# A change to a kernel

A Trainium2 kernel in raw Bass. Each change is traced through the code before it is run; then its result is given, and at the end why.

## The inputs

The reference program's inputs, by name, type and shape:

~~~text
x: float32 [32, 128, 512]
itok_B_0_7: int32 [32]
itok_B_0_8: int32 [32]
condB_tauraws: float32 [32]
cond_256: float32 [32, 128]
condB_bn2: float32 [32]
cond_1024: float32 [32, 512]
condB_zX: float32 [32]
condB_zY: float32 [32]
condB_zR: float32 [32]
L0_cond_weight: float32 [8, 512, 512]
L0_cond_bias: float32 [8, 512]
L1_cond_W1: float32 [10, 512, 128]
L1_cond_b1: float32 [10, 128]
L1_cond_W2: float32 [10, 128, 512]
L1_cond_b2: float32 [10, 512]
L1_cond_gamma: float32 [10, 512]
L1_cond_beta: float32 [10, 512]
L2_cond_tau_ctx: float32 []
L2_cond_Wg: float32 [512, 1024]
L2_cond_bg: float32 [512]
L2_cond_Wn1: float32 [128, 512]
L2_cond_bn1: float32 [128]
L2_cond_Wsoma: float32 [512, 512]
L2_cond_bsoma: float32 [512]
L2_cond_Wtemp: float32 [512, 512]
L2_cond_btemp: float32 [512]
L2_cond_Wout: float32 [512, 512]
L2_cond_gamma: float32 [512]
L2_cond_beta: float32 [512]
~~~

## The kernel

This version passes the check below. Parts that the changes do not touch are left out, as marked.

~~~python
import concourse.bass as bass
from concourse import mybir
from contextlib import ExitStack
def cond_resid_kernel(nc, x, xt, subject, language, tau, wn2, bn2, blend, zx, zy, zr, l0_w, l0_b,
                      l1_w1, l1_b1, l1_w2, l1_b2, l1_gamma, l1_beta, tau_ctx, wg, cols, wn1,
                      wsoma, wtemp, wout, l2_gamma, l2_beta, out):
    f32, f32r, bf16, i32 = mybir.dt.float32, mybir.dt.float32r, mybir.dt.bfloat16, mybir.dt.int32
    ALU, ACT, AX = mybir.AluOpType, mybir.ActivationFunctionType, mybir.AxisListType
    P = 128
    NB, T, C = x.shape
    NP = NB // 2
    NS = l0_w.shape[0]
    NL, _, H1 = l1_w1.shape
# ... lines 14 to 18 left out
    NK = T // Q
# ... lines 20 to 26 left out
    assert T == P and D == QUAD and C == 512 and H1 == P and HN == P and NL <= QUAD and NS <= QUAD and NB % 2 == 0
    with ExitStack() as ctx:
# ... lines 29 to 53 left out
        zt = sb("zt", [P, NB, 4])
# ... lines 55 to 59 left out
        scal = sb("scal", [P, 2])
        b2_t = b0_t
        ids_sb = sb("ids_sb", [1, 2, NB], i32)
        n_work = 0
        plan = {}
        for name, width in (("u", NG * C), ("acc", CC * W2), ("soma", CC * W2), ("prod", 2 * C), ("nb", C), ("x3", C), ("before", C), ("after", C),
                            ("h1T", W2), ("m", W2),
                            ("tg", 2 * W2), ("mn", 2 * D), ("small", 32), ("x2b", 4 * C),
                            ("xs", 2 * C), ("xT", C), ("actT", C), ("xb", C), ("X2", CC * W2)):
            plan[name] = (n_work, width)
            n_work += width
        work = sb("work", [P, n_work])
        def buf(name):
            o, w = plan[name]
            return work[:, o:o + w]
        u = buf("u").rearrange("p (s c) -> p s c", s=NG)
        x2b = buf("x2b").rearrange("p (h r c) -> p h r c", h=2, r=2)
        acc_q = buf("acc").rearrange("p (a r t) -> p a r t", a=CC, r=2)
        prod = buf("prod").rearrange("p (n c) -> p n c", n=2)
        tn = prod
        temp_q = buf("prod").rearrange("p (r a t) -> p r a t", r=2, a=CC)
        gate = buf("prod").rearrange("p (a t) -> p a t", a=CC)
        soma = buf("soma").rearrange("p (a t) -> p a t", a=CC)
# ... lines 83 to 94 stand in the diff
        xb = buf("xb")
        g_q = buf("X2").rearrange("p (a r t) -> p a r t", a=CC, r=2)
        sm = buf("small")
        st_a, mv_a, rs_a = sm[:, 0:6], sm[:, 8:10], sm[:, 12:14]
        st_c, mv_c, rs_c = sm[:, 16:22], sm[:, 24:26], sm[:, 28:30]
        xh = sb("xh", [P, 2, CC, T], f32r)
        x2h = sb("x2h", [P, 2, CC, W2], f32r)
        th = sb("th", [P, 2, CC, 2, T], f32r)
        sgh = th
        gh = sb("gh", [P, 2, C], f32r)
        amath = sb("amath", [P, 2, C], f32r)
        ms = sb("ms", [P, 2, T], f32r)
        msh = amath[:, 0, 0:W2]
        prep = [0]
        def scratch(width, dt=f32):
            v = work[:, prep[0]:prep[0] + width]
            prep[0] += width
            assert prep[0] <= plan["small"][0]
            return v.bitcast(dt) if dt is not f32 else v
        raw = scratch(2 * CC * C).rearrange("p (s a c) -> p s a c", s=2, a=CC)
        early = scratch(2 * C)
        lnat, lnat2 = scratch(D + 2), scratch(D + 2)
        zraw = scratch(3 * NB).rearrange("p (z b) -> p z b", z=3)
# ... lines 118 to 134 left out
        RING = bank[4:6]
# ... lines 136 to 147 left out
        ids_loaded = sem("ids_loaded")
        iota_ready = sem("iota_ready")
        pool_done = sem("pool_done")
        dchain = sem("dve_step_done")
        achain = sem("act_step_done")
        expo_ready = sem("expo_ready")
        raw_decay = sem("raw_decay")
        blend_turned = sem("blend_turned")
        blend_soft = sem("blend_soft")
        blend_back = sem("blend_back")
        blend_shift = sem("blend_shift")
        blend_exp = sem("blend_exp")
        blend_copied = sem("blend_copied")
        vj_hi = sem("vj_hi")
        vj_lo = sem("vj_lo")
        zt_ready = sem("zt_ready")
        names = """x_loaded_0 x_loaded_1 xT_loaded w0_loaded w1_loaded w2_loaded gamma_loaded beta_loaded out_stored
            b0_loaded b1_loaded b2_loaded xb0_ready xb2_ready
            xhi_ready xlo_ready w0hi_ready w0lo_ready l0_done x1_ready x1T_turned x1T_ready h_done h_ready
            l1_done y_ready st1_ready mv1_ready ve1_ready rs1_ready t1_ready xb_ready x2_ready
            x2T_turned x2hi_ready x2lo_ready x2T_ready x2b_ready
            h1_done h1_ready mod_done mt_ready m_ready msh_ready ms_ready mn_turned mn_ready
            z2_done z2_summed wg_done tg_ready gT_ready g_turned ghi_ready glo_ready
# ... lines 171 to 177 stand in the diff
        def past(p, n):
            return p >= n
        STEPS = range(-8, NP + 1)
        MATRICES = [(wg[C:2 * C], wg_r[:, :, CC:2 * CC], 1.0), (wg[0:C], wg_r[:, :, 0:CC], 1.0),
                    (wsoma, wsoma_r, 1.0), (wtemp, wtemp_r, 1.0), (wout, wout_r, 0.5)]
        N_CONST = 9
        N_CONST2 = 3
        N_POOL = 3 + 2
        ADDS = [0] * (NT + 1)
        for n in range(NT):
            ADDS[n + 1] = ADDS[n] + (len(W_TILES[n // 2]) if n >= 2 else 0)
        assert ADDS[NT] == N_ADD
        block = ctx.enter_context(nc.Block())
        @block.sync
        def _(sp):
            with nc.allow_non_contiguous_dma(reason="small constant rows and columns"):
                sp.dma_start(ids_sb[0:1, 0, :], subject.rearrange("(a b) -> a b", a=1)).then_inc(ids_loaded, 16)
                sp.dma_start(ids_sb[0:1, 1, :], language.rearrange("(a b) -> a b", a=1)).then_inc(ids_loaded, 16)
                for dst, src in ((zraw[:, 0], zx), (zraw[:, 1], zy), (zraw[:, 2], zr)):
                    sp.dma_start(dst, src.partition_broadcast(P)).then_inc(const2_loaded, 16)
                sp.wait_ge(ids_loaded, 2 * 16)
                subjects, languages = {}, {}
                def load_ids(p, r):
                    b = 2 * p + r
                    subjects[b] = sp.value_load(ids_sb[0:1, 0, b:b + 1], min_val=0, max_val=NS - 1)
                    languages[b] = sp.value_load(ids_sb[0:1, 1, b:b + 1], min_val=0, max_val=NL - 1)
# ... lines 204 to 207 left out
                def load_w0(p, r, half):
                    b = 2 * p + r
                    if half or b:
                        sp.wait_ge(S["w0hi_ready"], 2 * b + half)
                        sp.wait_ge(S["w0lo_ready"], 2 * b + half)
                    blocks = slice(half * P * CC // 2, (half + 1) * P * CC // 2)
                    sp.dma_start(w0_land[:, :, :], l0_w[subject_of(b), blocks].rearrange("s (a p) c -> p (s a) c", p=P)).then_inc(S["w0_loaded"], 16)
                def load_xT(p, r):
                    b = 2 * p + r
                    if b:
                        sp.wait_ge(S["xhi_ready"], b)
                        sp.wait_ge(S["xlo_ready"], b)
                    sp.dma_start(xT, xt[b:b + 1].rearrange("b p a t -> (b p) a t")).then_inc(S["xT_loaded"], 16)
                def load_x(p, r):
                    b = 2 * p + r
                    if past(p, 1):
                        sp.wait_ge(S["x2b_ready"], b - 1)
                        sp.wait_ge(S["x2T_turned"], b - 1)
                    sp.dma_start(xs[:, r], x[b:b + 1].rearrange("a t c -> (a t) c")).then_inc(S[f"x_loaded_{r}"], 16)
                def load_w1(p, r):
                    b = 2 * p + r
                    if b:
                        sp.wait_ge(S["h_done"], b)
                    sp.dma_start(w1_t[:, :, :], l1_w1[language_of(b)].rearrange("l (a p) h -> p (l a) h", p=P)).then_inc(S["w1_loaded"], 16)
                def load_b0(p, r):
                    b = 2 * p + r
                    if b:
                        sp.wait_ge(S["y_ready"], b)
                    sp.dma_start(b0_t[:, :], l0_b[subject_of(b)].rearrange("l c -> (l c)").partition_broadcast(P)).then_inc(S["b0_loaded"], 16)
                def load_b1(p, r):
                    b = 2 * p + r
                    if b:
                        sp.wait_ge(S["h_ready"], b)
                    sp.dma_start(b1_t[:, r:r + 1], l1_b1[language_of(b)].rearrange("l (h a) -> (l h) a", a=1)).then_inc(S["b1_loaded"], 16)
                def load_b2(p, r):
                    b = 2 * p + r
                    sp.wait_ge(S["xb0_ready"], b + 1)
                    sp.dma_start(b2_t[:, :], l1_b2[language_of(b)].rearrange("l c -> (l c)").partition_broadcast(P)).then_inc(S["b2_loaded"], 16)
                def load_w2(p, r):
                    b = 2 * p + r
                    if b:
                        sp.wait_ge(S["l1_done"], b)
                    sp.dma_start(w2_t[:, :], l1_w2[language_of(b)].rearrange("l h c -> (l h) c")).then_inc(S["w2_loaded"], 16)
                def load_gamma(p, r):
                    b = 2 * p + r
                    if b:
                        sp.wait_ge(S["t1_ready"], b)
                    sp.dma_start(gamma_t[:, :], l1_gamma[language_of(b)].rearrange("l c -> (l c)").partition_broadcast(P)).then_inc(S["gamma_loaded"], 16)
                def load_beta(p, r):
                    b = 2 * p + r
                    if b:
                        sp.wait_ge(S["x2_ready"], b)
# ... lines 260 to 276 stand in the diff
                        load_b0(i + 2, 1)
                    if live(i + 3):
                        load_ids(i + 3, 0)
                        load_w0(i + 3, 0, 0)
                        load_xT(i + 3, 0)
                    if live(i + 2):
                        load_beta(i + 2, 1)
                        load_b2(i + 2, 1)
                        load_w2(i + 2, 1)
                        load_b1(i + 2, 1)
                        load_gamma(i + 2, 1)
                    if live(i + 3):
                        load_w0(i + 3, 0, 1)
                        load_w2(i + 3, 0)
                    if live(i - 1):
                        store(i - 1, 1)
                    if live(i + 3):
                        load_b0(i + 3, 0)
                    if live(i):
                        shift_rows(i, 0)
                    if live(i + 3):
                        load_x(i + 3, 0)
                        load_xT(i + 3, 1)
                        load_gamma(i + 3, 0)
                        load_b1(i + 3, 0)
                        load_ids(i + 3, 1)
# ... lines 303 to 314 stand in the diff
                sp.wait_ge(S["out_stored"], 16 * NB)
        @block.gpsimd
        def _(pool):
            g_ = nc.gpsimd
            g_.memset(ident[:, :], 0.0).then_inc(pool_done, 1)
            pool.wait_ge(pool_done, 1)
            g_.affine_select(out=ident[:, :], in_=ident[:, :], compare_op=ALU.not_equal, fill=1.0, base=0,
                             pattern=[[-1, P]], channel_multiplier=1).then_inc(ident_ready, 1)
            g_.iota(e_p, pattern=[[0, 1]], base=0, channel_multiplier=1).then_inc(iota_ready, 1)
            g_.iota(e_decay, pattern=[[Q, NK], [0, D]], base=-1, channel_multiplier=0).then_inc(iota_ready, 1)
            g_.iota(e_spread, pattern=[[0, KG], [1, Q]], base=1, channel_multiplier=0).then_inc(iota_ready, 1)
            g_.iota(e_j, pattern=[[1, Q]], base=0, channel_multiplier=0).then_inc(iota_ready, 1)
            for n, value in enumerate((-0.5, EPS)):
                g_.memset(scal[:, n:n + 1], value).then_inc(pool_done, 1)
            n_done = 3
            def mask_spread():
                pool.wait_ge(raw_decay, 2)
                g_.affine_select(out=spread[:, :, :], in_=spread[:, :, :], compare_op=ALU.is_ge, fill=0.0, base=0,
                                 pattern=[[-D, KG], [0, Q]], channel_multiplier=1).then_inc(pool_done, 1)
                pool.wait_ge(pool_done, n_done + 1)
                g_.affine_select(out=spread[:, :, :], in_=spread[:, :, :], compare_op=ALU.is_ge, fill=0.0, base=D - 1,
                                 pattern=[[D, KG], [0, Q]], channel_multiplier=-1).then_inc(pool_done, 1)
                pool.wait_ge(pool_done, n_done + 2)
            def x_lo(p, r):
# ... lines 339 to 342 left out
                g_.tensor_tensor(xh[:, 1], xT, xh[:, 0].bitcast(f32), ALU.subtract).then_inc(S["xlo_ready"], 1)
            def x_plus_b0(p, r):
# ... lines 345 to 347 left out
                g_.tensor_tensor(xs[:, r], xs[:, r], b0_t[:, :], ALU.add).then_inc(S["xb0_ready"], 1)
            def x1_plus_b2(p, r):
# ... lines 350 to 352 left out
                g_.tensor_tensor(b2_t[:, :], b2_t[:, :], xs[:, r], ALU.add).then_inc(S["xb2_ready"], 1)
            def add_terms(p, n):
# ... lines 355 to 357 left out
                for k_, j in enumerate(W_TILES[w]):
                    width = NK * (Q - j)
                    dst = acc_q[:, 2 * half:2 * half + 2, :, NK * j:T]
                    src = prod[:, n % 2, at_:at_ + 4 * width].rearrange("p (a r t) -> p a r t", a=2, r=2)
                    before = ADDS[n] + k_
                    if before or past(p, 1):
                        pool.wait_ge(S["acc_ready"], N_ADD * p + before)
                    g_.tensor_tensor(dst, dst, src, ALU.add).then_inc(S["acc_ready"], 1)
                    at_ += 4 * width
            def rstd(mv, rs, n, p, r):
                b = 2 * p + r
                pool.wait_ge(S[f"mv{n}_ready"], b + 1)
                if 2 * p + r:
                    pool.wait_ge(S["x2_ready" if n == 1 else "x3_ready"], b)
                g_.tensor_tensor(rs[:, 0:1], mv[:, 1:2], scal[:, 1:2], ALU.add).then_inc(S[f"ve{n}_ready"], 1)
                pool.wait_ge(S[f"ve{n}_ready"], b + 1)
                g_.tensor_tensor(rs[:, 1:2], rs[:, 0:1], scal[:, 0:1], ALU.pow).then_inc(S[f"rs{n}_ready"], 1)
            def x_plus_beta(p, r):
                b = 2 * p + r
                pool.wait_ge(S["beta_loaded"], 16 * (b + 1))
                pool.wait_ge(S["x1_ready"], b + 1)
                g_.tensor_tensor(xb, xb, xs[:, r], ALU.add).then_inc(S["xb_ready"], 1)
            def x2_plus_beta(p, r):
                b = 2 * p + r
                pool.wait_ge(S["x2_ready"], b + 1)
                if past(p, 2):
                    pool.wait_ge(S["x3_ready"], b - 3)
# ... lines 385 to 403 stand in the diff
                if live(i - 1):
                    neighbours(i - 1, 1)
                if i == -2:
                    mask_spread()
                if live(i + 2):
                    x_lo(i + 2, 1)
                if live(i - 1):
                    row_neighbours(i - 1, 1)
                if live(i + 2):
                    rstd(mv_a, rs_a, 1, i + 2, 0)
                    x_plus_b0(i + 2, 1)
                if live(i - 1):
                    quadratic(i - 1, 1)
                if live(i + 2):
                    x_plus_beta(i + 2, 1)
                    x1_plus_b2(i + 2, 1)
                if live(i + 3):
                    x_lo(i + 3, 0)
                if live(i + 1):
                    add_terms(i + 1, 2)
                    add_terms(i + 1, 3)
                    add_terms(i + 1, 4)
                if live(i):
                    rstd(mv_c, rs_c, 2, i, 0)
                if live(i + 1):
                    add_terms(i + 1, 5)
                    add_terms(i + 1, 6)
                    add_terms(i + 1, 7)
                    add_terms(i + 1, 8)
                    add_terms(i + 1, 9)
                if i == -2:
                    pool.wait_ge(const_loaded, N_CONST * 16)
# ... lines 436 to 445 stand in the diff
                if live(i + 2):
                    x2_plus_beta(i + 2, 1)
                if live(i + 3):
                    x_plus_beta(i + 3, 0)
        @block.scalar
        def _(act):
            a_ = nc.scalar
            with nc.allow_non_contiguous_dma(reason="small constant rows"):
                def load_matrix(n):
                    act.dma_start(raw[:, n % 2], MATRICES[n][0].rearrange("(a p) c -> p a c", p=P)).then_inc(raw_loaded[n], 16)
                def one(dst, src):
                    act.dma_start(dst, src).then_inc(const_loaded, 16)
                one(cols_t[:, :], cols)
                one(bl_raw[0:D, :], blend)
                one(lnat[:, 0:D], tau.partition_broadcast(P))
                one(lnat[:, D + 1:D + 2], tau_ctx.partition_broadcast(P))
                one(wn2_raw, wn2)
                for dst, src in ((lnat[:, D:D + 1], tau), (bn2_c[:, :], bn2)):
                    one(dst, src.partition_broadcast(KG).rearrange("k (d a) -> k d a", a=1))
                one(gamma2[:, :], l2_gamma.partition_broadcast(P))
                one(beta2[:, :], l2_beta.partition_broadcast(P))
                act.dma_start(wn1_raw, wn1.rearrange("(a p) h -> p a h", p=P)).then_inc(wn1_loaded, 16)
            def hi_parts(n):
                act.wait_ge(raw_loaded[n], 16)
                _, parts, factor = MATRICES[n]
                for a in range(CC):
                    a_.activation(parts[:, 0, a], raw[:, n % 2, a], ACT.Copy, scale=factor).then_inc(hi_made, 1)
            def w0_hi(p, r, half):
# ... lines 474 to 477 left out
                a_.activation(w0_r[:, 0, half * CC // 2:(half + 1) * CC // 2], w0_land[:, :, :], ACT.Copy).then_inc(S["w0hi_ready"], 1)
            def x_hi(p, r):
# ... lines 480 to 483 left out
                a_.activation(xh[:, 0], xT, ACT.Copy).then_inc(S["xhi_ready"], 1)
            def x1_turned(p, r):
# ... lines 486 to 489 left out
                a_.activation(actT, B_A1[:, :].rearrange("p (a t) -> p a t", a=CC), ACT.Copy).then_inc(S["x1T_ready"], 1)
            def relu(p, r):
# ... lines 492 to 494 left out
                a_.activation(hT, hT_ps, ACT.Relu, bias=b1_t[:, r:r + 1]).then_inc(S["h_ready"], 1)
            def x2_hi(p, r):
# ... lines 497 to 500 left out
                a_.activation(x2h[:, 0, :, r * T:(r + 1) * T], B_A1[:, :].rearrange("p (a t) -> p a t", a=CC), ACT.Copy).then_inc(S["x2hi_ready"], 1)
            def x2_turned(p, r):
# ... lines 503 to 507 left out
                a_.activation(g_q[:, :, r].rearrange("p a (q k) -> p a q k", q=Q),
                              B_A1[:, :].rearrange("p (a k q) -> p a q k", a=CC, q=Q), ACT.Copy).then_inc(S["x2T_ready"], 1)
            def mod_hidden(p):
                act.wait_ge(S["h1_done"], p + 1)
                a_.activation(h1T, h1T_ps, ACT.Gelu, bias=bn1_c).then_inc(S["h1_ready"], 1)
            def mod_tanh(p):
# ... lines 514 to 517 left out
                a_.activation(m_q.rearrange("p (r q k) -> p r q k", r=2, q=Q),
                              mt_ps.rearrange("p (r k q) -> p r q k", r=2, q=Q), ACT.Tanh,
                              bias=bn2_c[:, :], scale=0.5).then_inc(S["mt_ready"], 1)
            def mod_scaled(p):
                act.wait_ge(S["mt_ready"], p + 1)
                a_.activation(m_q, m_q, ACT.Copy, scale=0.25, bias=0.5).then_inc(S["m_ready"], 1)
            def mod_on_lo_rows(p):
# ... lines 525 to 527 left out
                a_.activation(msh, m_q, ACT.Copy, scale=lo_rows[:, :]).then_inc(S["msh_ready"], 1)
            def mod_rows(p):
# ... lines 530 to 532 left out
                a_.activation(mn, mn_ps[:, :, 0:D], ACT.Copy).then_inc(S["mn_ready"], 1)
            def wg_tanh(p, a):
# ... lines 535 to 539 left out
                a_.activation(tg[:, a % 2].rearrange("p (r q k) -> p r q k", r=2, q=Q),
                              GATES[a][:, 0:W2].rearrange("p (r k q) -> p r q k", r=2, q=Q), ACT.Tanh,
                              bias=bg_c[:, a:a + 1], scale=0.5).then_inc(S["tg_ready"], 1)
            def g_hi(p, r):
# ... lines 544 to 546 left out
                a_.activation(gh[:, 0], G_ROWS[r][:, :], ACT.Copy).then_inc(S["ghi_ready"], 1)
            def amat_hi(p, r):
# ... lines 549 to 551 left out
                a_.activation(amath[:, 0], amat, ACT.Copy).then_inc(S["amathi_ready"], 1)
            def soma_gelu(p, a):
# ... lines 554 to 556 left out
                a_.activation(soma[:, a], GATES[a][:, 0:W2], ACT.Gelu, bias=bsoma_c[:, a:a + 1]).then_inc(S["soma_ready"], 1)
            def tn_copy(p, r):
                b = 2 * p + r
                act.wait_ge(S["spread_done"], NG * (b + 1))
                if r == 0:
                    act.wait_ge(S["acc_ready"], N_ADD * (p + 1))
                a_.activation(tn[:, r], SPREADS[r][:, :], ACT.Copy).then_inc(S["tn_ready"], 1)
            def t_hi(p, r):
                b = 2 * p + r
                act.wait_ge(S["temp_ready"], b + 1)
                if r == 0 and past(p, 1):
                    act.wait_ge(S["out_done"], b)
                a_.activation(th[:, 0, :, r], temp_q[:, r], ACT.Copy).then_inc(S["thi_ready"], 1)
            def gate_tanh(p, a):
                act.wait_ge(S["gate_done"], CC * p + a + 1)
                a_.activation(gate[:, a].rearrange("p (r k q) -> p r k q", r=2, q=Q),
                              GATES[a][:, 0:W2].rearrange("p (r q k) -> p r k q", r=2, q=Q), ACT.Tanh,
                              bias=btemp_c[:, a:a + 1], scale=0.5).then_inc(S["gate_ready"], 1)
            def sg_hi(p, half):
                act.wait_ge(S["sg_ready"], CC * p + 2 * half + 2)
                act.wait_ge(S["gate_done"], CC * (p + 1))
                blocks = slice(2 * half, 2 * half + 2)
                a_.activation(sgh[:, 0, blocks].rearrange("p a r t -> p a (r t)"), gate[:, blocks], ACT.Copy).then_inc(S["sghi_ready"], 1)
            def slopes(p, r):
# ... lines 581 to 587 stand in the diff
                act.wait_ge(achain, 1)
                a_.activation(lnat2, lnat2, ACT.Exp, scale=-1.0).then_inc(achain, 1)
                act.wait_ge(achain, 2)
                a_.activation(lnat2, lnat2, ACT.Ln, bias=1.0).then_inc(achain, 1)
            def exps():
                act.wait_ge(blend_shift, 1)
                a_.activation(bl_t, bl_t, ACT.Exp).then_inc(blend_exp, 1)
                act.wait_ge(expo_ready, 1)
                a_.activation(decay[:, :, :], decay[:, :, :], ACT.Exp).then_inc(raw_decay, 1)
                a_.activation(spread[:, :, :], e_spread_f, ACT.Exp, scale=lnat[:, D:D + 1]).then_inc(raw_decay, 1)
                a_.activation(alpha_j, e_j_f, ACT.Exp, scale=lnat[:, D:D + 1]).then_inc(achain, 1)
                a_.activation(alpha_ctx, lnat[:, D + 1:D + 2], ACT.Exp).then_inc(achain, 1)
            def mod_weights():
                act.wait_ge(wn1_loaded, 16)
                a_.activation(wn1_r[:, 0], wn1_raw, ACT.Copy).then_inc(wn_made, 1)
                a_.activation(wn2_t[:, :].rearrange("p (r d) -> p r d", r=KG), wn2_raw.unsqueeze(1).to_broadcast([P, KG, D]), ACT.Copy).then_inc(wn_made, 1)
            def vj_hi_parts(distances):
                act.wait_ge(blend_copied, 1)
                for j in distances:
                    a_.activation(vj[:, j], blend_n[:, :], ACT.Copy, scale=alpha_j[:, j:j + 1]).then_inc(vj_hi, 1)
            def next_matrix(n):
                act.wait_ge(lo_made, CC * (n - 1))
                act.dma_start(raw[:, n % 2], MATRICES[n][0].rearrange("(a p) c -> p a c", p=P)).then_inc(raw_loaded[n], 16)
            for i in STEPS:
# ... lines 612 to 721 left out
        def _(dve):
# ... lines 723 to 728 left out
            def lo_parts(n):
                _, parts, factor = MATRICES[n]
                for a in range(CC):
                    dve.wait_ge(hi_made, CC * n + a + 1)
                    v_.scalar_tensor_tensor(parts[:, 1, a], raw[:, n % 2, a], factor, parts[:, 0, a].bitcast(f32),
                                            ALU.mult, ALU.subtract).then_inc(lo_made, 1)
# ... lines 735 to 742 left out
            def lap_factors():
                dve.wait_ge(const2_loaded, N_CONST2 * 16)
                link(v_.tensor_scalar(zt[:, :, 0], zraw[:, 2], 1.0, None, ALU.add))
                link(v_.scalar_tensor_tensor(zt[:, :, 0], zraw[:, 0], -2.0, zt[:, :, 0], ALU.mult, ALU.add))
                link(v_.scalar_tensor_tensor(zt[:, :, 0], zraw[:, 1], -2.0, zt[:, :, 0], ALU.mult, ALU.add))
                link(v_.tensor_copy(zt[:, :, 1], zraw[:, 1]))
                link(v_.tensor_copy(zt[:, :, 2], zraw[:, 0]))
                v_.tensor_scalar(zt[:, :, 3], zraw[:, 2], -1.0, None, ALU.mult).then_inc(zt_ready, 1)
            def exponents():
                dve.wait_ge(iota_ready, 4)
                dve.wait_ge(const_loaded, N_CONST * 16)
                link(v_.tensor_scalar(bn2_c[:, :], bn2_c[:, :], 0.5, None, ALU.mult))
                link(v_.tensor_scalar(bg_c, bg_c, 0.5, None, ALU.mult))
                link(v_.tensor_scalar(btemp_c, btemp_c, 0.5, None, ALU.mult))
# ... lines 757 to 759 left out
                link(v_.tensor_scalar(t_f, t_f, 1.0 / NK, None, ALU.mult))
                link(v_.scalar_tensor_tensor(t_f, k_f, Q - 1.0 / NK, t_f, ALU.mult, ALU.add))
                dve.wait_ge(achain, 3)
                link(v_.tensor_scalar(lnat, lnat, 0.0, None, ALU.max))
                link(v_.tensor_tensor(lnat, lnat, lnat2, ALU.add))
                link(v_.tensor_scalar(lnat, lnat, -1.0, None, ALU.mult))
# ... lines 766 to 768 left out
                link(v_.tensor_tensor(decay[:, :, :], decay[:, :, :],
                                      lnat[:, 0:D].unsqueeze(1).to_broadcast([P, NK, D]), ALU.mult))
# ... lines 771 to 777 left out
            def blend_softmax():
                dve.wait_ge(blend_exp, 1)
                link(v_.tensor_reduce(out=bl_m, in_=bl_t, op=ALU.add, axis=AX.X))
                link(v_.reciprocal(bl_m, bl_m))
                for r in range(KG):
                    v_.tensor_tensor(bl_rep[:, :, r], bl_t, bl_m.unsqueeze(2).to_broadcast([P, CC, D]), ALU.mult).then_inc(blend_soft, 1)
            def decays():
# ... lines 785 to 787 left out
                link(v_.tensor_tensor(decay[:, :, :], decay[:, :, :], keep, ALU.mult))
                link(v_.tensor_scalar(ctx_decay[:, :, :], ctx_decay[:, :, :], alpha_ctx, None, ALU.mult))
# ... lines 790 to 796 left out
            def vj_lo_parts(distances):
                lows = slice(P // 2, P)
                for j in distances:
                    dve.wait_ge(vj_hi, j + 1)
                    v_.scalar_tensor_tensor(vj[lows, j], blend_n[lows, :], alpha_j[lows, j:j + 1], vj[lows, j].bitcast(f32),
                                            ALU.mult, ALU.subtract).then_inc(vj_lo, 1)
            def x1_row(p, r):
# ... lines 804 to 806 left out
                v_.tensor_tensor(xs[:, r], B_A2[:, :], xs[:, r], ALU.add).then_inc(S["x1_ready"], 1)
            def y_row(p, r):
# ... lines 809 to 812 left out
                v_.tensor_tensor(xs[:, r], B_A2[:, :], b2_t[:, :], ALU.add).then_inc(S["y_ready"], 1)
            def y_stats(p, r):
                b = 2 * p + r
                dve.wait_ge(S["y_ready"], b + 1)
                v_.bn_stats(st_a, xs[:, r]).then_inc(S["st1_ready"], 1)
# ... lines 818 to 821 left out
            def centred(p, r):
# ... lines 823 to 825 left out
                v_.scalar_tensor_tensor(xs[:, r], xs[:, r], mv_a[:, 0:1], gamma_t[:, :], ALU.subtract, ALU.mult).then_inc(S["t1_ready"], 1)
            def x2_row(p, r):
# ... lines 828 to 830 left out
                v_.scalar_tensor_tensor(xs[:, r], xs[:, r], rs_a[:, 1:2], xb, ALU.mult, ALU.add).then_inc(S["x2_ready"], 1)
# ... lines 832 to 837 left out
            def ctx_sums(p, a):
                dve.wait_ge(S["z2_done"], CC * p + a + 1)
                v_.tensor_tensor_scan(GATES[a][:, 0:W2], ctx_decay[:, :, :].rearrange("p r t -> p (r t)"), GATES[a][:, 0:W2], 0.0,
                                      ALU.mult, ALU.add).then_inc(S["z2_summed"], 1)
# ... lines 842 to 847 left out
            def gated(p, a):
# ... lines 849 to 852 left out
                v_.scalar_tensor_tensor(g_a, tg[:, a % 2], 1.0, g_a, ALU.add, ALU.mult).then_inc(S["gT_ready"], 1)
            def state_weights(p, r):
# ... lines 855 to 860 left out
                v_.tensor_tensor(amat.rearrange("p (k d) -> p k d", d=D), decay[:, :, :],
                                 mn[:, r].unsqueeze(1).to_broadcast([P, NK, D]), ALU.mult).then_inc(S["amat_ready"], 1)
# ... lines 863 to 868 left out
            def chunk_terms(p, n):
# ... lines 870 to 878 left out
                for j in W_TILES[w]:
                    width = NK * (Q - j)
                    src = RING[n % 2][:, at_:at_ + 4 * width].rearrange("p (a r t) -> p a r t", a=2, r=2)
                    if n < 2:
                        dst = acc_q[:, 2 * half:2 * half + 2]
                    else:
                        dst = prod[:, n % 2, at_:at_ + 4 * width].rearrange("p (a r t) -> p a r t", a=2, r=2)
                    ins = v_.tensor_tensor(dst, src, g_q[:, 2 * half:2 * half + 2, :, 0:width], ALU.mult)
                    at_ += 4 * width
                ins.then_inc(S["p_ready"], 1)
            def blend_state(p, r, s_):
# ... lines 890 to 893 left out
                v_.tensor_tensor(u[:, s_], STATES[r][s_][:, :], blend_n[:, :], ALU.mult).then_inc(S["u_ready"], 1)
            def temporal(p, r):
# ... lines 896 to 898 left out
                    dve.wait_ge(S["acc_ready"], N_ADD * (p + 1))
                v_.tensor_tensor(temp_q[:, r].rearrange("p a (q k) -> p a q k", q=Q),
                                 B_C[:, :].rearrange("p (a k q) -> p a q k", a=CC, q=Q),
                                 acc_q[:, :, r].rearrange("p a (q k) -> p a q k", q=Q), ALU.add).then_inc(S["temp_ready"], 1)
            def temporal_lo(p, r):
                b = 2 * p + r
                dve.wait_ge(S["thi_ready"], b + 1)
                v_.tensor_tensor(th[:, 1, :, r], temp_q[:, r], th[:, 0, :, r].bitcast(f32), ALU.subtract).then_inc(S["tlo_ready"], 1)
            def soma_gate(p, a):
                dve.wait_ge(S["gate_ready"], CC * p + a + 1)
                v_.scalar_tensor_tensor(gate[:, a], gate[:, a], 1.0, soma[:, a], ALU.add, ALU.mult).then_inc(S["sg_ready"], 1)
            def soma_gate_lo(p, half):
                dve.wait_ge(S["sghi_ready"], 2 * p + half + 1)
                blocks = slice(2 * half, 2 * half + 2)
                v_.tensor_tensor(sgh[:, 1, blocks].rearrange("p a r t -> p a (r t)"), gate[:, blocks],
                                 sgh[:, 0, blocks].rearrange("p a r t -> p a (r t)").bitcast(f32), ALU.subtract).then_inc(S["sglo_ready"], 1)
            def out_stats(p, r):
                b = 2 * p + r
                dve.wait_ge(S["out_done"], b + 1)
                v_.bn_stats(st_c, B_C[:, :]).then_inc(S["st2_ready"], 1)
            def out_aggregate(p, r):
                b = 2 * p + r
                dve.wait_ge(S["st2_ready"], b + 1)
# ... lines 922 to 939 stand in the diff
                v_.scalar_tensor_tensor(nb, nb, zt[:, b, 2:3], after, ALU.mult, ALU.add).then_inc(S["lap_ready"], 1)
            def final(p, r):
# ... lines 942 to 948 stand in the diff
                    ctx_sums(i + 1, 3)
                if live(i):
                    soma_gate_lo(i, 1)
                if live(i + 2):
                    x2_row(i + 2, 0)
                if i == -1:
                    lo_parts(4)
                if live(i - 1):
                    final_sum(i - 1, 1)
                    final(i - 1, 1)
                if live(i + 1):
                    gated(i + 1, 1)
                if live(i + 3):
                    w0_lo(i + 3, 0, 0)
                if live(i + 2):
                    x1_row(i + 2, 1)
                if live(i + 1):
                    gated(i + 1, 2)
                    gated(i + 1, 3)
                    chunk_terms(i + 1, 0)
                    chunk_terms(i + 1, 1)
                    chunk_terms(i + 1, 2)
                    chunk_terms(i + 1, 3)
                    state_weights(i + 1, 0)
# ... lines 973 to 990 left out
                if live(i):
                    x3_row(i, 0)
# ... lines 993 to 1018 left out
                    blend_shifted()
                if live(i + 1):
                    state_weights_lo(i + 1, 1)
                if live(i + 3):
                    w0_lo(i + 3, 0, 1)
                if live(i):
                    out_aggregate(i, 1)
                if live(i + 2):
                    x2_row(i + 2, 1)
                if i == -2:
                    mod_weights()
                if live(i + 1):
                    blend_state(i + 1, 1, 0)
                    blend_state(i + 1, 1, 1)
                    blend_state(i + 1, 1, 2)
                if i == -3:
                    blend_softmax()
                if live(i + 1):
                    blend_state(i + 1, 1, 3)
                if live(i):
                    out_centred(i, 1)
                if live(i + 2):
                    x2_lo(i + 2, 1)
                if i == -3:
# ... lines 1043 to 1048 stand in the diff
                    final_sum(i, 0)
                if live(i + 1):
                    temporal(i + 1, 0)
                if live(i):
                    final(i, 0)
                if live(i + 1):
                    temporal(i + 1, 1)
                    temporal_lo(i + 1, 0)
                if i == -2:
                    lo_parts(3)
                if live(i + 1):
                    temporal_lo(i + 1, 1)
                if live(i + 3):
# ... lines 1062 to 1068 stand in the diff
                if live(i + 1):
                    soma_gate(i + 1, 0)
                if live(i + 3):
                    y_row(i + 3, 0)
                if live(i + 2):
                    ctx_sums(i + 2, 0)
                if live(i + 3):
                    y_stats(i + 3, 0)
                if live(i + 2):
                    mod_split(i + 2)
                if live(i + 1):
                    soma_gate(i + 1, 1)
                if live(i + 3):
                    y_aggregate(i + 3, 0)
                    w0_lo(i + 3, 1, 1)
                if live(i + 2):
                    ctx_sums(i + 2, 1)
                if live(i + 1):
                    soma_gate(i + 1, 2)
                    soma_gate(i + 1, 3)
                    soma_gate_lo(i + 1, 0)
                if live(i + 2):
                    gated(i + 2, 0)
                if i == -1:
# ... lines 1093 to 1100 left out
        def _(pe):
            mm = nc.tensor.matmul
            def turn(dst, src):
                for a in range(CC):
                    ins = nc.tensor.transpose(dst[:, a * P:(a + 1) * P], src[:, a * P:(a + 1) * P], ident[:, :])
                return ins
            def rows_times(dst, act, weight, blocks, start, stop):
                for a in blocks:
                    for x_part, w_part in ((0, 0), (0, 1), (1, 0)):
                        ins = mm(dst, act[:, x_part, a], weight[:, w_part, a],
                                 start=(start and a == 0 and x_part + w_part == 0), stop=(stop and a == CC - 1 and x_part == 1))
                return ins
            def cols_times(dst, weight, act, first_block, o, onto=False):
                for a in range(CC):
                    for w_part, x_part in ((0, 0), (0, 1), (1, 0)):
                        ins = mm(dst, weight[:, w_part, first_block + a, o * P:(o + 1) * P], act[:, x_part, a],
# ... lines 1117 to 1133 left out
            def x1_turn(p, r):
# ... lines 1135 to 1140 left out
                turn(B_A1, xs[:, r]).then_inc(S["x1T_turned"], 1)
            def hidden(p, r):
# ... lines 1143 to 1145 left out
                for a in range(CC):
                    ins = mm(hT_ps, w1_t[:, a], actT[:, a], start=(a == 0), stop=(a == CC - 1))
# ... lines 1148 to 1153 left out
            def x2_turn(p, r):
# ... lines 1155 to 1160 left out
                turn(B_A1, xs[:, r]).then_inc(S["x2T_turned"], 1)
# ... lines 1162 to 1239 left out
            def tn_turn(p, r):
# ... lines 1241 to 1244 left out
                elif past(p, 1):
                    pe.wait_ge(S["n2_ready"], b)
                turn(B_C, tn[:, r]).then_inc(S["tn_turned"], 1)
            def project(p, r):
                b = 2 * p + r
                pe.wait_ge(S["sglo_ready"], 2 * p + 2)
                if r:
                    pe.wait_ge(S["n2_ready"], b)
# ... lines 1253 to 1377 left out
def kernel(**inputs):
# ... lines 1379 to 1385 left out
    nb, t, c = x.shape
    laid["xT"] = x.reshape(nb, t, c // 128, 128).transpose(0, 3, 2, 1)
# ... lines 1388 to 1402 left out
~~~

## The check

Each version is built for the chip and then run in the instruction-level simulator with its race detector on. The run must end, and the outputs must be finite and agree with the reference within bounds. A version can fail by a data race, a semaphore race, a deadlock, NaN or inf, wrong values, a read of memory that it has not written, or a refusal by the build. The simulator fills memory that was never written with NaN and refuses most reads of bytes that still belong to an earlier tile.

## Change 1, to the kernel above

~~~diff
--- before.py
+++ after.py
@@ -83,12 +83,14 @@
         nb, x3 = buf("nb"), buf("x3")
         before, after = buf("before"), buf("after")
         EVEN, N_SHIFT = P - 16, 6
-        slope, fin = after, nb
         h1T, m_q = buf("h1T"), buf("m")
         tg = buf("tg").rearrange("p (n t) -> p n t", n=2)
         amat = buf("tg")
         mn = buf("mn").rearrange("p (r d) -> p r d", r=2)
         xs = buf("xs").rearrange("p (r c) -> p r c", r=2)
+        LAST = NB - 1
+        def end_buffers(b):
+            return (xs[:, 0], xs[:, 1], xb, buf("actT")) if b == LAST else (x3, before, nb, after)
         xT = buf("xT").rearrange("p (a t) -> p a t", a=CC)
         actT = buf("actT").rearrange("p (a t) -> p a t", a=CC)
         hT = buf("actT")[:, 0:T]
@@ -171,7 +173,7 @@
             amat_ready amathi_ready amatlo_ready w_done p_ready acc_ready soma_done soma_ready
             state_done u_ready spread_done tn_ready tn_turned temp_ready thi_ready tlo_ready
             gate_done gate_ready sg_ready sghi_ready sglo_ready out_done st2_ready mv2_ready ve2_ready rs2_ready
-            n2_ready x3_ready shifted rows_ready nb_ready nbe_ready slope_ready quad_ready lap_ready fin_ready""".split()
+            n2_ready x3_ready shifted shifted_last rows_ready nb_ready nbe_ready slope_ready quad_ready lap_ready fin_ready""".split()
         S = {n: sem(n) for n in names}
         def live(p):
             return 0 <= p < NP
@@ -260,17 +262,18 @@
                     sp.dma_start(xb, l1_beta[language_of(b)].rearrange("l c -> (l c)").partition_broadcast(P)).then_inc(S["beta_loaded"], 16)
                 def shift_rows(p, r):
                     b = 2 * p + r
+                    x3, before, _, after = end_buffers(b)
                     sp.wait_ge(S["x3_ready"], b + 1)
-                    if b:
+                    if b and b < LAST:
                         sp.wait_ge(S["lap_ready"], b)
                         sp.wait_ge(S["fin_ready"], b)
                     for dst, src in ((before[1:EVEN + 1], x3[0:EVEN]), (before[EVEN + 1:P], x3[EVEN:P - 1]), (before[0:1], x3[1:2]),
                                      (after[0:EVEN], x3[1:EVEN + 1]), (after[EVEN:P - 1], x3[EVEN + 1:P]), (after[P - 1:P], x3[P - 2:P - 1])):
-                        sp.dma_start(dst, src).then_inc(S["shifted"], 16)
+                        sp.dma_start(dst, src).then_inc(S["shifted_last" if b == LAST else "shifted"], 16)
                 def store(p, r):
                     b = 2 * p + r
                     sp.wait_ge(S["fin_ready"], b + 1)
-                    sp.dma_start(out[b:b + 1].rearrange("a t c -> (a t) c"), fin).then_inc(S["out_stored"], 16)
+                    sp.dma_start(out[b:b + 1].rearrange("a t c -> (a t) c"), end_buffers(b)[2]).then_inc(S["out_stored"], 16)
                 for i in STEPS:
                     if live(i + 2):
                         load_w1(i + 2, 1)
@@ -303,12 +306,14 @@
                         load_w0(i + 3, 1, 0)
                         load_w1(i + 3, 0)
                         load_beta(i + 3, 0)
-                    if live(i):
+                    if live(i) and i < NP - 1:
                         store(i, 0)
                     if live(i + 3):
                         load_b2(i + 3, 0)
                     if live(i):
                         shift_rows(i, 1)
+                    if i == NP - 1:
+                        store(i, 0)
                     if live(i + 3):
                         load_w0(i + 3, 1, 1)
                         load_x(i + 3, 1)
@@ -385,19 +390,25 @@
                 g_.tensor_tensor(x2b[:, p % 2, r], xs[:, r], beta2[:, :], ALU.add).then_inc(S["x2b_ready"], 1)
             def neighbours(p, r):
                 b = 2 * p + r
+                x3, _, nb, _ = end_buffers(b)
                 pool.wait_ge(S["x3_ready"], b + 1)
-                if 2 * p + r:
+                if b and b < LAST:
                     pool.wait_ge(S["out_stored"], 16 * b)
                 g_.tensor_tensor(nb[:, 1:C - 1], x3[:, 0:C - 2], x3[:, 2:C], ALU.add).then_inc(S["nb_ready"], 1)
                 g_.tensor_tensor(nb[:, 0:C:C - 1], x3[:, 1:C - 1:C - 3], x3[:, 1:C - 1:C - 3], ALU.add).then_inc(S["nbe_ready"], 1)
             def row_neighbours(p, r):
                 b = 2 * p + r
-                pool.wait_ge(S["shifted"], N_SHIFT * 16 * (b + 1))
+                _, before, _, after = end_buffers(b)
+                if b == LAST:
+                    pool.wait_ge(S["shifted_last"], N_SHIFT * 16)
+                else:
+                    pool.wait_ge(S["shifted"], N_SHIFT * 16 * (b + 1))
                 g_.tensor_tensor(before, before, after, ALU.add).then_inc(S["rows_ready"], 1)
             def quadratic(p, r):
                 b = 2 * p + r
+                x3, _, _, after = end_buffers(b)
                 pool.wait_ge(S["slope_ready"], b + 1)
-                g_.tensor_tensor(after, slope, x3, ALU.mult).then_inc(S["quad_ready"], 1)
+                g_.tensor_tensor(after, after, x3, ALU.mult).then_inc(S["quad_ready"], 1)
             for i in STEPS:
                 if live(i + 2):
                     x1_plus_b2(i + 2, 0)
@@ -436,10 +447,15 @@
                 if live(i + 2):
                     x2_plus_beta(i + 2, 0)
                     rstd(mv_a, rs_a, 1, i + 2, 1)
-                if live(i):
+                if live(i) and i < NP - 1:
                     row_neighbours(i, 0)
                     rstd(mv_c, rs_c, 2, i, 1)
                     neighbours(i, 0)
+                    quadratic(i, 0)
+                if i == NP - 1:
+                    neighbours(i, 0)
+                    rstd(mv_c, rs_c, 2, i, 1)
+                    row_neighbours(i, 0)
                     quadratic(i, 0)
                 if live(i + 3):
                     x_plus_b0(i + 3, 0)
@@ -581,7 +597,8 @@
                 b = 2 * p + r
                 act.wait_ge(S["x3_ready"], b + 1)
                 act.wait_ge(S["rows_ready"], b + 1)
-                a_.activation(slope, x3, ACT.Identity, scale=zt[:, b, 3:4], bias=zt[:, b, 0:1]).then_inc(S["slope_ready"], 1)
+                x3, _, _, after = end_buffers(b)
+                a_.activation(after, x3, ACT.Identity, scale=zt[:, b, 3:4], bias=zt[:, b, 0:1]).then_inc(S["slope_ready"], 1)
             def logs():
                 act.wait_ge(const_loaded, N_CONST * 16)
                 a_.activation(lnat2, lnat, ACT.Abs).then_inc(achain, 1)
@@ -922,18 +939,21 @@
                 v_.bn_aggr(mv_c, st_c).then_inc(S["mv2_ready"], 1)
             def out_centred(p, r):
                 b = 2 * p + r
+                x3 = end_buffers(b)[0]
                 dve.wait_ge(S["mv2_ready"], b + 1)
-                if b:
+                if b and b < LAST:
                     dve.wait_ge(S["quad_ready"], b)
                     dve.wait_ge(S["nbe_ready"], b)
                 v_.scalar_tensor_tensor(x3, B_C[:, :], mv_c[:, 0:1], gamma2[:, :], ALU.subtract, ALU.mult).then_inc(S["n2_ready"], 1)
             def x3_row(p, r):
                 b = 2 * p + r
+                x3 = end_buffers(b)[0]
                 dve.wait_ge(S["n2_ready"], b + 1)
                 dve.wait_ge(S["rs2_ready"], b + 1)
                 v_.scalar_tensor_tensor(x3, x3, rs_c[:, 1:2], x2b[:, p % 2, r], ALU.mult, ALU.add).then_inc(S["x3_ready"], 1)
             def final_sum(p, r):
                 b = 2 * p + r
+                _, _, nb, after = end_buffers(b)
                 dve.wait_ge(S["quad_ready"], b + 1)
                 dve.wait_ge(S["nb_ready"], b + 1)
                 dve.wait_ge(S["nbe_ready"], b + 1)
@@ -942,7 +962,8 @@
                 b = 2 * p + r
                 dve.wait_ge(S["lap_ready"], b + 1)
                 dve.wait_ge(S["rows_ready"], b + 1)
-                v_.scalar_tensor_tensor(fin, before, zt[:, b, 1:2], nb, ALU.mult, ALU.add).then_inc(S["fin_ready"], 1)
+                _, before, nb, _ = end_buffers(b)
+                v_.scalar_tensor_tensor(nb, before, zt[:, b, 1:2], nb, ALU.mult, ALU.add).then_inc(S["fin_ready"], 1)
             low_rows()
             for i in STEPS:
                 if live(i + 1):
@@ -1043,6 +1064,8 @@
                     lo_parts(0)
                 if live(i + 3):
                     x1_row(i + 3, 0)
+                if i == NP - 1:
+                    x3_row(i, 1)
                 if i == 0:
                     dve.wait_ge(zt_ready, 1)
                 if live(i):
@@ -1062,7 +1085,7 @@
                     w0_lo(i + 3, 1, 0)
                 if i == -3:
                     decays()
-                if live(i):
+                if live(i) and i < NP - 1:
                     x3_row(i, 1)
                 if i == -2:
                     vj_lo_parts(range(Q))
~~~

### Trace

**Step 1. Hunks in order.**
- Aliases `slope` and `fin` go; `LAST = NB - 1` and `end_buffers(b)` arrive. For LAST it gives x3=`xs[:,0]`, before=`xs[:,1]`, nb=`xb`, after=`actT`.
- New semaphore `shifted_last`.
- `shift_rows`: buffers by b; no lap/fin waits at LAST; other semaphore there.
- `store`: source is `end_buffers(b)[2]`.
- SP order: in step NP-1, `store(i,0)` moves behind `shift_rows(i,1)`.
- Pool `neighbours`: no `out_stored` wait at LAST. `row_neighbours`: `shifted_last`. `quadratic`: in place on `after`.
- Pool order in step NP-1: neighbours, rstd, row_neighbours, quadratic.
- ACT `slopes`: buffers by b.
- DVE `out_centred`, `x3_row`, `final_sum`, `final`: buffers by b; `out_centred` drops quad/nbe waits at LAST.
- DVE order: in step NP-1, `x3_row(i,1)` moves ahead of `final_sum(i,0)`.

**Step 2. Names.** Does a local assignment shadow a name before its use? In `slopes` the unpacking stands before the activation, and in `final` before the operation. `end_buffers` is defined in the outer scope and reads the outer x3, before, nb and after, which no outer line rebinds. The `before = ADDS[n] + k_` in `add_terms` is its own local. All printed uses of `fin` and `slope` are replaced. Each buffer is [128, 512] f32, since C is 512 and `xT`, `actT`, `nb` all have width C. `buf("actT")` is the flat view, so slices such as `nb[:, 0:C:C - 1]` meet two-dimensional operands everywhere. One extra semaphore brings the listed names to about 92, with a few dozen others, under the 256 on the core, of which some are reserved.

**Step 3. For b < LAST.** With b=0 the tuple is (x3, before, nb, after), so `store` reads nb, which was `fin`, and `slopes` writes after, which was `slope`. The condition `b and b < LAST` equals the old one for these b. A middle trip, b=5 with NB=32: `shift_rows` waits lap 5 and fin 5, `neighbours` waits 80. Nothing changes.

**Step 4. First write into xs[:,0] at LAST.** `out_centred(NP-1,1)` writes `xs[:,0]` in step NP-1 with only `mv2_ready` ≥ NB. Who still touches those bytes?
- `load_x` for batch NP is never issued, as `live(i + 3)` is false.
- DVE's `x1_row` to `x2_row` for batch NP-1 ran by step NP-3 and fed `x2_ready`.
- PE's `x2_turn(NP-1,0)` read them; its result, through `x2T_turned`, the hi/lo parts and the modulation, lies upstream of this batch's output, so `out_done` covers it. The middle of this chain is partly left out.
- Pool's `x2_plus_beta(NP-1,0)` read them in step NP-3. No wait on `x2b_ready` stands in `out_centred`. But DVE ran `x3_row(NP-1,0)` earlier in the same step, with `rs2_ready` ≥ LAST. That increment comes from `rstd(mv_c, rs_c, 2, i, 0)` in Pool's step NP-1, much later in its queue. The Trainium skill's GPSIMD page warns that cores may skew between consecutive instructions, yet an instruction completes only when all eight cores finished, and each core takes its instructions in order. A core's share of the rstd therefore follows its share of the earlier read, so the wait covers the read on all cores.

**Step 5. xs[:,1] as `before` at LAST.** The six DMAs wait `x3_ready` ≥ NB. That comes from `x3_row(NP-1,1)`, which waits `rs2_ready` ≥ NB, after `x2_plus_beta(NP-1,1)` in Pool order. `x2_turn(NP-1,1)` is upstream of the pair's output as well. `final(NP-2,1)` touches the old before, not xs. Ordered.

**Step 6. actT as `after`, xb as `nb`.** `hT` is part of actT: written by `relu`, read by the l1 matmuls, whose `l1_done` precedes `y_row`, and so x2 and x3. The shift DMAs wait x3. For xb, the last load is `load_beta(NP-1,1)`; its readers are `x_plus_beta` on Pool and `x2_row` on DVE. `neighbours(NP-1,1)` on Pool waits `x3_ready` ≥ NB, which DVE raises after `x2_row`. Clean on both.

**Step 7. Inside LAST.** x3=`xs[:,0]` has no writer after `x3_row`, so the DMAs, `neighbours`, `slopes` and `quadratic` only read it. `row_neighbours` waits `shifted_last` ≥ 96, all six DMAs in full. `slopes` overwrites actT after `rows_ready` ≥ NB, so the reader of `after` is done. `quadratic` waits `slope_ready`; `final_sum` waits quad, nb and nbe; `final` waits lap and rows. The store waits `fin_ready` ≥ NB and reads xb.

**Step 8. Can the dropped waits hurt batch LAST-1?** It holds the old four. While LAST's x3 and shifts run, `final_sum(NP-1,0)` reads old nb and after; LAST writes neither. The WAR on old x3, previously closed by quad and nbe, has no writer left.

**Step 9. Semaphore counts.** `row_neighbours(NP-1,0)` waits `shifted` ≥ 96·LAST. LAST's DMAs may be in flight now, but they raise `shifted_last`, so they cannot fill that count. `out_stored`: `neighbours(NP-1,0)` waits 16·(LAST-1); `store(NP-1,0)` needs `fin_ready` ≥ LAST, which needs `nb_ready` from that very `neighbours`, so it cannot contribute early. The two last stores can overlap, and the only later wait is 16·NB, the full sum.

**Step 10. Deadlock, step NP-1.**
- DVE stops at `x3_row(i,1)` for `rs2_ready` ≥ NB.
- Pool must first pass `neighbours(i,0)`: `x3_ready` ≥ LAST was raised by `x3_row(i,0)`, and `out_stored` needs `store(i-1,1)`, whose `final(i-1,1)` stands early in DVE's step. SP reaches that store before `shift_rows(i,0)`.
- `rstd(...,i,1)` needs `mv2_ready` ≥ NB from `out_aggregate(i,1)`, ahead of the moved line on DVE, and `x3_ready` ≥ LAST. It does not sit behind `row_neighbours` any more. DVE proceeds.
- SP: `shift_rows(i,1)` waits `x3_ready` ≥ NB, now met without `final(i,0)`. `store(i,0)` then waits `fin_ready` ≥ LAST.
- Pool: `row_neighbours(i,0)` needs shifts already issued; ACT `slopes(i,0)` follows `rows_ready`; `quadratic(i,0)` follows; DVE `final_sum(i,0)`, `final(i,0)` follow.
- Step NP: Pool `neighbours`, `row_neighbours`, `quadratic` for LAST, DVE `final_sum`/`final`, SP `store(i-1,1)`. ACT's calls in its step loop are left out. No cycle.

**Step 11. Is x3_row(i,1) run once?** At i=NP-1 the old site has `i < NP - 1` and is skipped; the new one runs. For smaller i only the old site runs. `store(i,0)` has the same exclusive pair, and at i=NP neither fires.

**Step 12. Operands.** Every operand is SBUF f32 except `B_C`, read by DVE as before. All compute operands start at partition 0, so no quadrant mismatch. Pool touches no PSUM.

**Step 13. Weighing.** No fault stands. The riskiest new access is `out_centred(LAST)` writing `xs[:,0]` after Pool's beta add read it; `x3_row(i,0)`'s `dve.wait_ge(S["rs2_ready"], b + 1)` closes it. The forecast is a pass, with residual risk in the left-out call order.

Verdict before the run: it passes the check (chance of passing: 88 in 100).

### Result

The version passed the check.

## Why change 1 passed

A near version failed with a semaphore race:

~~~text
SemaphoreRace: SP (I-2558) increments semaphore 212:shifted from 2976 to 2992 and is not ordered after Pool (I-4200)'s wait for it >= 2976, which can be met by SP (I-2551) (incremented it to 2896), SP (I-2552) (incremented it to 2912), SP (I-2553) (incremented it to 2928), SP (I-2554) (incremented it to 2944), SP (I-2555) (incremented it to 2960), SP (I-2556) (incremented it to 2976) and also by SP (I-2552) (incremented it to 2912), SP (I-2553) (incremented it to 2928), SP (I-2554) (incremented it to 2944), SP (I-2555) (incremented it to 2960), SP (I-2556) (incremented it to 2976) and this update: on hardware the wait may pass after either.
~~~

From that version to this one:

~~~diff
--- before.py
+++ after.py
@@ -174,5 +174,5 @@
             state_done u_ready spread_done tn_ready tn_turned temp_ready thi_ready tlo_ready
             gate_done gate_ready sg_ready sghi_ready sglo_ready out_done st2_ready mv2_ready ve2_ready rs2_ready
-            n2_ready x3_ready shifted rows_ready nb_ready nbe_ready slope_ready quad_ready lap_ready fin_ready""".split()
+            n2_ready x3_ready shifted shifted_last rows_ready nb_ready nbe_ready slope_ready quad_ready lap_ready fin_ready""".split()
         S = {n: sem(n) for n in names}
         def live(p):
@@ -270,5 +270,5 @@
                     for dst, src in ((before[1:EVEN + 1], x3[0:EVEN]), (before[EVEN + 1:P], x3[EVEN:P - 1]), (before[0:1], x3[1:2]),
                                      (after[0:EVEN], x3[1:EVEN + 1]), (after[EVEN:P - 1], x3[EVEN + 1:P]), (after[P - 1:P], x3[P - 2:P - 1])):
-                        sp.dma_start(dst, src).then_inc(S["shifted"], 16)
+                        sp.dma_start(dst, src).then_inc(S["shifted_last" if b == LAST else "shifted"], 16)
                 def store(p, r):
                     b = 2 * p + r
@@ -400,5 +400,8 @@
                 b = 2 * p + r
                 _, before, _, after = end_buffers(b)
-                pool.wait_ge(S["shifted"], N_SHIFT * 16 * (b + 1))
+                if b == LAST:
+                    pool.wait_ge(S["shifted_last"], N_SHIFT * 16)
+                else:
+                    pool.wait_ge(S["shifted"], N_SHIFT * 16 * (b + 1))
                 g_.tensor_tensor(before, before, after, ALU.add).then_inc(S["rows_ready"], 1)
             def quadratic(p, r):
~~~

The easy place to break was the count on the row shifts. Change 1 replaces `if b:` by `if b and b < LAST:` in `shift_rows`, so the last batch no longer waits for `lap_ready` and `fin_ready`. In the passing kernel its DMAs came behind both, which `x3_ready` alone already gave, since `x3_row(i, 1)` stood after `final(i, 0)` on DVE: `lap_ready` follows `quad_ready`, which follows `slope_ready` and `rows_ready`, so Pool's earlier wait had already passed.

The message gives the numbers. The wait for 2976 is 96 · 31, thus b = 30; with LAST the next batch, LAST is 31 and NB 32. In the near version SP's I-2558 takes `shifted` from 2976 to 2992 without being ordered after that wait. It is likely the first DMA of batch 31. The message lists it as able to stand in for I-2551, one of batch 30's six likely shifts.

Here batch 31 raises `S["shifted_last" if b == LAST else "shifted"]` and Pool waits for `N_SHIFT * 16` = 96 on it, all six DMAs. The rule comes from the message. The Trainium skill's DMA page gives the hardware reason: DMAs in flight sharing one semaphore can fill a count before the earlier one has landed.

The moved buffers hold too: `rs2_ready` in `x3_row(i, 0)` orders Pool's earlier read of `xs[:, 0]` before `out_centred` of the last batch.

The trace in hindsight. The forecast was right. Step 9 decided it: the last DMAs "raise `shifted_last`, so they cannot fill that count", which is the near version's fault seen in advance. Recounted: 92 names, 96 per batch, and 16·(LAST-1) = 480 for `neighbours` of batch 30. Step 13 ranked the write into `xs[:,0]` as riskiest, while the near run failed on the count of `shifted`. Step 4's middle chain to `out_done` and step 10's ACT call order rested on left-out lines. The simulator's pass settles for its model that no deadlock or reported race remains there; a chip run is not run.

To carry over. When a change drops a wait before DMAs so that two batches' transfers can be in flight, check whether the later batch's increments can meet the earlier batch's wait on the same semaphore, even if the buffers are separate.
